# A change to a kernel

A Trainium2 kernel in Tile for eight cores. Each change is traced through the code before it is run; then its result is given, and at the end why.

## The inputs

From the reference program:

~~~python
kernel_name = 'mk_adj_preln_d2_adj_r2_426c06'
_drawn_inputs = setup_float32
def setup_float32(seed: int=0):
    np.random.seed(seed)
    _w = jnp.asarray
    def _rec_inputs():
        import jax
        import jax.numpy as jnp
        _gk = jax.random.key(0)
        x = -0.000929 + 1 * jax.random.normal(jax.random.fold_in(_gk, 1), (8192, 64), jnp.float32)
        _a = jax.random.bernoulli(jax.random.fold_in(_gk, 2), 0.000244141, (8192, 8192))
        _a = jnp.logical_or(_a, jnp.eye(8192, dtype=bool))
        _af = _a.astype(jnp.float32)
        _af = _af * jax.random.uniform(jax.random.fold_in(_gk, 3), (8192, 8192), jnp.float32, 0.05, 1)
        adj = _af
        return (x, adj)
    x, adj = _rec_inputs()
    def _L0_gnn_setup():
        import jax, jax.numpy as jnp
        import numpy as np
        HOP = 2
        N = 8192
        HIDDEN = 64
        key = jax.random.key(0)
        k1, k2, k3 = jax.random.split(key, 3)
        user_embs = jax.random.normal(k1, (N, HIDDEN), dtype=jnp.float32)
        adj = jax.random.uniform(k2, (N, N), dtype=jnp.float32)
        limit = float(np.sqrt(6.0 / (2 * HIDDEN + HIDDEN)))
        W = jax.random.uniform(k3, (HOP, 2 * HIDDEN, HIDDEN), dtype=jnp.float32, minval=-limit, maxval=limit)
        return {'user_embs': user_embs, 'adj': adj, 'W': W}
    _L0_gnn_all = _L0_gnn_setup()
    _L0_gnn_in = {k: v for k, v in _L0_gnn_all.items() if k in ('W',)}
    del _L0_gnn_all
    def _L1_gnn_setup():
        import jax, jax.numpy as jnp
        import numpy as np
        N = 8192
        NFEAT = 64
        NHID = 64
        key = jax.random.key(0)
        k1, k2, k3, k4 = jax.random.split(key, 4)
        x = jax.random.normal(k1, (N, NFEAT), dtype=jnp.float32)
        adj_matrix = jax.random.uniform(k2, (N, N), dtype=jnp.float32)
        degree_norm = jax.random.uniform(k3, (N, 1), dtype=jnp.float32)
        W = jax.random.normal(k4, (NFEAT, NHID), dtype=jnp.float32) / np.sqrt(NFEAT)
        b = jnp.zeros((NHID,), dtype=jnp.float32)
        return {'x': x, 'adj_matrix': adj_matrix, 'degree_norm': degree_norm, 'W': W, 'b': b}
    _L1_gnn_all = _L1_gnn_setup()
    _L1_gnn_in = {k: v for k, v in _L1_gnn_all.items() if k in ('W', 'b')}
    del _L1_gnn_all
    return {'x': x, 'adj': adj, 'L0_gnn_W': _L0_gnn_in['W'], 'L1_gnn_W': _L1_gnn_in['W'], 'L1_gnn_b': _L1_gnn_in['b']}
def setup_float32(seed=0):
    import zlib
    import numpy as np
    out = dict(_drawn_inputs(seed))
    spreads = {'L1_gnn_b': (0.0, 0.1)}
    factors = {}
    for name, (base, spread) in spreads.items():
        noise = np.random.default_rng([zlib.crc32(name.encode()), seed]).standard_normal(out[name].shape)
        drawn = base * np.exp(spread * noise) if base else spread * noise
        out[name] = jnp.asarray(drawn.astype(out[name].dtype))
    for name, factor in factors.items():
        out[name] = (out[name] * factor).astype(out[name].dtype)
    return out
def setup_inputs():
    return {k: jnp.asarray(v).astype(jnp.bfloat16) for k, v in setup_float32(0).items()}
~~~

## The kernel

This version passes the check below.

~~~python
import concourse.bass as bass
import concourse.tile as tile
from concourse import mybir
from concourse.masks import make_identity
BF = mybir.dt.bfloat16
FP = mybir.dt.float32
ALU = mybir.AluOpType
ACT = mybir.ActivationFunctionType
ENG = mybir.EngineType
GROUPS = [list(range(8))]
EPS = 1e-5
ZSCALE = 3.4e38
ZVAL = 1.1283791671
NSG = 3
ROUND = 12582912.0
def input_shard_spec():
    return {}
def kernel(tc, ins, outs):
    nc = tc.nc
    x, adj, W0, W1, bias = (ins[k] for k in ("x", "adj", "L0_gnn_W", "L1_gnn_W", "L1_gnn_b"))
    out = outs[0]
    pid_sp = nc.sync.partition_id()
    adj_v = adj[:, :].rearrange("(q i s) (b f) -> s b i q f", i=32, s=64, b=4)
    x_v = x[:, :].rearrange("(p s) f -> p s f", s=64)
    out_v = out[:, :].rearrange("(p r s) f -> p r s f", r=8, s=8)
    with (
        tc.sbuf_pool(name="const", bufs=1) as const,
        tc.sbuf_pool(name="big", bufs=1) as big,
        tc.sbuf_pool(name="work", bufs=2) as work,
        tc.psum_pool(name="hop", bufs=4) as hop,
        tc.psum_pool(name="misc", bufs=2) as misc,
    ):
        Y1 = const.tile([128, 8, 512], BF, name="Y1")
        Y2A = const.tile([128, 8, 192], BF, name="Y2A")
        Y2 = {i: const.tile([128, 8, 64], BF, name="Y2_%d" % i) for i in range(5, 8)}
        Y2B = const.tile([128, 8, 128], BF, name="Y2B")
        stages = [const.tile([128, 2048], BF, name="st_%d" % i) for i in range(7)]
        nst = [0]
        pieces = ((0, 1), (1, 2), (2, 4), (4, 6), (6, 8))
        H3 = [Y1[:].rearrange("p r f -> p (r f)")[:, 512 * a:512 * b].rearrange("p (r f) -> p r f", r=8)
              for a, b in pieces]
        G = [stages[i][:].rearrange("p (r f) -> p r f", r=8) for i in range(2)]
        dests = [Y1[:], Y2A[:], Y2B[:]] + [y[:] for y in Y2.values()] + H3 + G
        xo = const.tile([128, 8, 64], BF, name="xo")
        nc.sync.dma_start(out=xo[:], in_=x_v[:, bass.ds(pid_sp * 8, 8), :])
        wl = const.tile([128, 5, 64], BF, name="wl")
        for hh in range(2):
            sl = slice(64 * hh, 64 * hh + 64)
            nc.gpsimd.dma_start(out=wl[sl, 0:4, :], in_=W0[:, :, :].rearrange("k (u f) m -> f (k u) m", f=64))
            nc.gpsimd.dma_start(out=wl[sl, 4, :], in_=W1[:, :])
        brow = const.tile([1, 2, 64], BF, name="brow")
        for hh in range(2):
            nc.gpsimd.dma_start(out=brow[:, hh, :], in_=bias[None, :])
        ident = const.tile([128, 128], BF, name="ident")
        mhalf = const.tile([128, 8], FP, name="mhalf")
        nc.gpsimd.memset(mhalf[:], -0.5)
        warm = const.tile([128, 2], FP, name="warm")
        nc.scalar.activation(warm[:, 0:1], mhalf[:, 0:1], ACT.Derivative_Erf)
        make_identity(nc, ident[:])
        ones = const.tile([128, 128], BF, name="ones")
        nc.gpsimd.memset(ones[:], 1.0)
        identf = const.tile([128, 128], FP, name="identf")
        make_identity(nc, identf[:])
        selq = const.tile([128, 32], FP, name="selq")
        for b in range(4):
            nc.gpsimd.tensor_copy(selq[32 * b:32 * b + 32, :], identf[32 * b:32 * b + 32, 32 * b:32 * b + 32])
        BD = const.tile([128, 5, 128], BF, name="BD")
        nc.gpsimd.memset(BD[:], 0.0)
        for hh in range(2):
            sl = slice(64 * hh, 64 * hh + 64)
            nc.scalar.copy(BD[sl, 0:5, sl], wl[sl, :, :])
        W0T, WL = BD[:, 0, :], BD[:, 4, :]
        AT = big.tile([128, 8, 32, 256], BF, name="AT")
        AT32 = AT[:].bitcast(FP)
        with (
            tc.collective(replica_groups=GROUPS, shared_outs=dests, sems=16) as cc,
            tc.manual_schedule(engines={ENG.PE, ENG.DVE, ENG.Activation, ENG.Pool}),
        ):
            S_Y1, S_Y2, S_H3, S_G = cc.sems[0], cc.sems[1:6], cc.sems[6:11], cc.sems[11:16]
            def exchange(dst, src, sem):
                inc = cc.remote_dma_broadcast_einops(dst, src, remote_sem=sem, repeat="R p f -> S p R f")
                cc.wait_inc(sem, inc, acquire=[dst])
            def load(s, q):
                st = stages[nst[0] % 7]
                nst[0] += 1
                nc.sync.dma_start(
                    out=st[:], in_=adj_v[bass.ds(pid_sp * 8 + s, 1), :, :, q, :].rearrange("o b i f -> (o b) i f"))
                return st
            dact = const.tile([128, 4, 8], FP, name="dact")
            nc.gpsimd.memset(dact[:], 0.0)
            def transpose(st, s, q):
                nc.vector.transpose(
                    out=AT32[:, (s % 2) * 4 + s // 2, :, 32 * q:32 * q + 32],
                    in_=st[:].bitcast(FP).rearrange("p (j J) -> p J j", J=32),
                )
            dzero = const.tile([128, 4, 8], FP, name="dzero")
            nc.gpsimd.memset(dzero[:], 2048.0 * ZVAL)
            def count_zeros(st, s, q):
                sg = work.tile([128, 2048], BF, tag="sg", name="sg", bufs=NSG)
                nc.scalar.activation(sg[:], st[:], ACT.Derivative_Erf, scale=ZSCALE, accum_out=dzero[:, q, s:s + 1])
            def count_act(st, s, q):
                sg = work.tile([128, 2048], BF, tag="sg", name="sg", bufs=NSG)
                nc.scalar.activation(sg[:], st[:], ACT.Sign)
                yield
                nc.scalar.activation(sg[:], sg[:], ACT.Square, accum_out=dact[:, q, s:s + 1])
            def count_dve(st, s, q):
                nc.vector.tensor_scalar(st[:], st[:], 0.0, 0.0, ALU.not_equal, ALU.add, accum_out=dact[:, q, s:s + 1])
            def hop_block(pt, Y, lo, sp, s, start, stop, col=None):
                col = s % 2 if col is None else col
                sl = slice(64 * col, 64 * col + 64)
                for R in range(8):
                    c = 8 * R + sp
                    nc.tensor.matmul(
                        pt[:, sl], AT[:, (s % 2) * 4 + s // 2, c // 2, c % 2::2], Y[:, R, lo:lo + 64],
                        start=start and R == 0, stop=stop and R == 7, skip_group_check=True)
            pre = const.tile([128, 8, 64], FP, name="pre")
            cpad = [const.tile([128, 2, 64], BF, name="cpad_%d" % i) for i in range(2)]
            def ln_stats(src, n, dt):
                st6 = work.tile([128, n, 6], FP, tag="ln6_%d" % n, name="ln6", bufs=4 if n < 8 else 1)
                mv = work.tile([128, n, 2], FP, tag="lnmv_%d" % n, name="lnmv", bufs=4 if n < 8 else 1)
                for i in range(n):
                    nc.vector.bn_stats(st6[:, i, :], src[:, i, :])
                for i in range(n):
                    nc.vector.bn_aggr(mv[:, i, :], st6[:, i, :])
                if n == 8:
                    cen = pre
                elif n == 1:
                    cen = cpad.pop(0)
                else:
                    cen = work.tile([128, n, 64], dt, tag="lnc_%d" % n, name="lnc", bufs=3)
                for i in range(n):
                    nc.vector.tensor_scalar(cen[:, i, :], src[:, i, :], mv[:, i, 0:1], 0.0, ALU.subtract, ALU.max)
                ve = work.tile([128, n], FP, tag="lnve_%d" % n, name="lnve", bufs=4 if n < 8 else 1)
                nc.vector.tensor_scalar(ve[:], mv[:, :, 1], EPS, None, ALU.add)
                rs = work.tile([128, n], FP, tag="lnrs_%d" % n, name="lnrs", bufs=4 if n < 8 else 1)
                nc.gpsimd.tensor_tensor(rs[:], ve[:], mhalf[:, 0:n], ALU.pow)
                return cen, rs
            h0 = const.tile([128, 8, 64], BF, name="h0")
            cen0, rs0 = ln_stats(xo, 8, FP)
            sts = {(0, q): load(0, q) for q in range(4)}
            transpose(sts[0, 0], 0, 0)
            transpose(sts[0, 1], 0, 1)
            for i in range(8):
                nc.vector.tensor_scalar(h0[:, i, :], cen0[:, i, :], rs0[:, i:i + 1], None, ALU.mult)
            h0T = const.tile([128, 4, 128], BF, name="h0T")
            ps = misc.tile([128, 512], BF, tag="m", name="ps_t")
            for t in range(4):
                nc.tensor.transpose(ps[:, t * 128:(t + 1) * 128], h0[:, 2 * t:2 * t + 2, :], ident[:])
            nc.scalar.copy(h0T[:].rearrange("p a b -> p (a b)"), ps[:])
            ps = misc.tile([128, 512], FP, tag="m", name="ps_y")
            for t in range(4):
                nc.tensor.matmul(ps[:, t * 128:(t + 1) * 128], h0T[:, t, :], W0T, start=True, stop=True)
            y1 = const.tile([128, 512], BF, name="y1")
            nc.scalar.copy(y1[:], ps[:])
            exchange(Y1[:], y1[:], S_Y1)
            ps = misc.tile([128, 64], FP, tag="m", name="ps_br")
            nc.tensor.matmul(ps[:], ones[0:1, :], brow[:, 0, :], start=True, stop=True)
            brep = const.tile([128, 64], FP, name="brep")
            nc.scalar.copy(brep[:], ps[:])
            x1 = const.tile([128, 4, 128], BF, name="x1")
            nc.gpsimd.memset(x1[:], 0.0)
            for c in cpad:
                nc.gpsimd.memset(c[:], 0.0)
            x1T = const.tile([128, 4, 128], BF, name="x1T")
            nc.gpsimd.memset(x1T[:], 0.0)
            y2 = const.tile([128, 8, 64], BF, name="y2")
            pt2 = [hop.tile([128, 128], FP, tag="hop", name="hop2") for _ in range(4)]
            acc1 = []
            def hop1(s):
                t, half = s // 2, s % 2
                sl = slice(64 * half, 64 * half + 64)
                if s in (0, 3):
                    acc1.append(hop.tile([128, 192], FP, tag="h1a", name="h1a", bufs=1))
                if s < 5:
                    pt = acc1[s // 3][:, 64 * (s % 3):64 * (s % 3) + 64]
                else:
                    pt = hop.tile([128, 64], FP, tag="hop1", name="hop1", bufs=1)[:]
                nc.tensor.matmul(pt, h0T[:, t, :], BD[:, 1, sl], start=s in (0, 3, 5, 6, 7), stop=False,
                                 skip_group_check=True)
                for c in range(64):
                    R, sp = c // 8, c % 8
                    nc.tensor.matmul(
                        pt, AT[:, half * 4 + t, c // 2, c % 2::2], Y1[:, R, 64 * sp:64 * sp + 64],
                        start=False, stop=(c == 63 and s in (2, 4, 5, 6, 7)), skip_group_check=True)
                return pt
            def post_batch(lo, hi, Y, sem):
                n, t0 = hi - lo, lo // 2
                ts = range(t0, (hi + 1) // 2)
                nc.scalar.activation(x1[:].rearrange("p a b -> p (a b)")[:, 64 * lo:64 * hi],
                                     acc1[lo // 3][:, 0:64 * n], ACT.Tanh)
                ps = misc.tile([128, 256], BF, tag="m", name="ps_x1")
                for t in ts:
                    nc.tensor.transpose(ps[:, 128 * (t - t0):128 * (t - t0) + 128], x1[:, t, :], ident[:])
                yield
                nc.scalar.copy(x1T[:, t0:t0 + len(ts), :].rearrange("p a b -> p (a b)"), ps[:, 0:128 * len(ts)])
                ps = misc.tile([128, 256], FP, tag="m", name="ps_y2")
                for t in ts:
                    a, b = max(lo, 2 * t), min(hi, 2 * t + 2)
                    nc.tensor.matmul(ps[:, 64 * (a - lo):64 * (b - lo)], x1T[:, t, :],
                                     BD[:, 2, 64 * (a - 2 * t):64 * (b - 2 * t)], start=t == t0,
                                     stop=t == ts[-1], skip_group_check=True)
                ya = y2[:, lo:hi, :].rearrange("p a b -> p (a b)")
                nc.scalar.copy(ya, ps[:, 0:64 * n])
                exchange(Y[:], ya, sem)
            def post1(s, pt):
                t, half = s // 2, s % 2
                sl = slice(64 * half, 64 * half + 64)
                nc.scalar.activation(x1[:, t, sl], pt, ACT.Tanh)
                ps = misc.tile([128, 128], BF, tag="m", name="ps_x1")
                nc.tensor.transpose(ps[:], x1[:, t, :], ident[:])
                yield
                nc.scalar.copy(x1T[sl, t, :], ps[sl, :])
                ps = misc.tile([128, 64], FP, tag="m", name="ps_y2")
                nc.tensor.matmul(ps[:], x1T[:, t, :], BD[:, 2, sl], start=True, stop=True)
                nc.scalar.copy(y2[:, s, :], ps[:])
                exchange(Y2[s][:], y2[:, s, :], S_Y2[s - 3])
            def hop2(sp, s, stop=False):
                Y, lo = (Y2A, 64 * sp) if sp < 3 else (Y2B, 64 * (sp - 3)) if sp < 5 else (Y2[sp], 0)
                hop_block(pt2[s // 2], Y, lo, sp, s, sp == 0 and s % 2 == 0, stop)
            def residual2(s):
                sl = slice(64 * (s % 2), 64 * (s % 2) + 64)
                nc.tensor.matmul(pt2[s // 2][:, sl], x1T[:, s // 2, :], BD[:, 3, sl], start=False, stop=False,
                                 skip_group_check=True)
            fill = []
            def run(n=99):
                while fill and n > 0:
                    hop2(*fill.pop(0))
                    n -= 1
            late = {
                3: [(sp, s) for s in range(4) for sp in range(3)],
                4: [(sp, 4) for sp in range(3)],
                5: [(sp, 5) for sp in range(3)] + [(sp, s) for sp in (3, 4) for s in range(6)],
                6: [(sp, 6) for sp in range(5)] + [(5, s) for s in range(7)],
            }
            ZEROS = {(s, q) for s in range(4) for q in range(3)} | {(4, 0)}
            SIGNS = {(5, 1), (5, 2), (5, 3), (6, 0)}
            COUNTS = {(s, 3) for s in range(4)} | {(4, 1)}
            squares = []
            GATE = {}
            gate = const.tile([1, 1], BF, name="gate")
            pend = None
            for s in range(8):
                for q in range(4):
                    if (s, q) in GATE:
                        nc.sync.dma_start(out=gate[:], in_=y2[0:1, GATE[s, q], 0:1])
                    if (s, q) not in sts:
                        sts[s, q] = load(s, q)
                    st = sts[s, q]
                    if s > 0 or q >= 2:
                        transpose(st, s, q)
                    if (s, q) in ZEROS:
                        count_zeros(st, s, q)
                        if (s, q) in ((3, 0), (4, 0)):
                            nc.scalar.activation(warm[:, 1:2], mhalf[:, 0:1], ACT.Tanh)
                    elif (s, q) in COUNTS:
                        count_dve(st, s, q)
                    elif (s, q) == (6, 0):
                        next(squares.pop(0), None)
                    elif (s, q) in SIGNS:
                        squares.append(count_act(st, s, q))
                        next(squares[-1])
                    if (s, q) == (4, 3):
                        count_dve(sts[4, 2], 4, 2)
                    if (s, q) == (5, 1):
                        count_dve(sts[4, 3], 4, 3)
                    if (s, q) == (5, 3):
                        count_dve(sts[5, 0], 5, 0)
                    if q == 0 and pend is not None:
                        run(2)
                        next(pend)
                        run(2)
                        next(pend, None)
                        pend = None
                        if s == 6:
                            squares.append(count_act(st, s, q))
                            next(squares[-1])
                            next(squares.pop(0), None)
                        while s == 7 and squares:
                            next(squares.pop(0), None)
                    if q == 0:
                        run(4 if s == 4 else 99)
                pt = hop1(s)
                if s == 2:
                    pend = post_batch(0, 3, Y2A, S_Y2[0])
                elif s == 4:
                    pend = post_batch(3, 5, Y2B, S_Y2[1])
                elif s > 4:
                    pend = post1(s, pt)
                fill += late.get(s, [])
            for q in range(4):
                count_dve(sts[7, q], 7, q)
            hop2(6, 0)
            next(pend)
            hop2(6, 1)
            hop2(6, 2)
            for _ in pend:
                pass
            assert not squares
            for s in range(3, 7):
                hop2(6, s)
            for s in range(8):
                residual2(s)
            hop2(0, 7)
            xn = const.tile([128, 8, 64], FP, name="xn")
            zz = const.tile([128, 8, 64], BF, name="zz")
            base = const.tile([128, 8, 64], FP, name="base")
            x2s = y1[:].rearrange("p (a b) -> p a b", a=8)
            def x2_tanh(a, b):
                c = 64 * (a % 2)
                nc.scalar.activation(x2s[:, a:b, :].rearrange("p a b -> p (a b)"),
                                     pt2[a // 2][:, c:c + 64 * (b - a)], ACT.Tanh)
            def x2_stats(a, b):
                nc.vector.tensor_tensor(xn[:, a:b, :], x2s[:, a:b, :], xo[:, a:b, :], ALU.add)
                return ln_stats(xn[:, a:b, :], b - a, BF)
            def z_block(k, cen, rs):
                a, b = pieces[k]
                n = 64 * (b - a)
                pc = hop.tile([128, 128], BF, tag="hop1", name="ps_c", bufs=1)
                nc.tensor.transpose(pc[:], cen[:].rearrange("p a b -> p (a b)"), ident[:])
                cT = work.tile([128, 128], BF, tag="cT", name="cT")
                nc.scalar.copy(cT[:], pc[:])
                yield
                ps = misc.tile([128, 128], FP, tag="m", name="ps_z")
                nc.tensor.matmul(ps[:, 0:n], cT[:], WL[:, 0:n], start=True, stop=True)
                for z in range(b - a):
                    nc.scalar.mul(zz[:, a + z, :], ps[:, 64 * z:64 * z + 64], rs[:, z:z + 1])
                exchange(H3[k], zz[:, a:b, :].rearrange("p a b -> p (a b)"), S_H3[k])
                yield
                for z in range(b - a):
                    nc.scalar.mul(base[:, a + z, :], ps[:, 64 * z:64 * z + 64], rs[:, z:z + 1])
            pt3 = []
            def hop3(sp, s, stop=False):
                k = next(i for i, (a, b) in enumerate(pieces) if a <= sp < b)
                hop_block(pt3[s % 4], H3[k], 64 * (sp - pieces[k][0]), sp, s, sp == 0 and s < 4, stop, s // 4)
            def hop3_rest(s):
                for sp in range(3, 8):
                    hop3(sp, s, stop=(sp == 7 and s >= 4))
            hop2(7, 0)
            x2_tanh(0, 1)
            hop2(1, 7)
            hop2(2, 7)
            hop2(7, 1, stop=True)
            x2_tanh(1, 2)
            z0 = z_block(0, *x2_stats(0, 1))
            hop2(3, 7)
            hop2(4, 7)
            next(z0)
            hop2(7, 2)
            hop2(7, 3, stop=True)
            x2_tanh(2, 4)
            next(z0)
            z1 = z_block(1, *x2_stats(1, 2))
            hop2(5, 7)
            next(z1)
            next(z0, None)
            hop2(7, 4)
            hop2(7, 5, stop=True)
            x2_tanh(4, 6)
            next(z1)
            z2 = z_block(2, *x2_stats(2, 4))
            hop2(6, 7)
            hop2(7, 6)
            next(z2)
            next(z1, None)
            hop2(7, 7, stop=True)
            x2_tanh(6, 8)
            pt3.extend(hop.tile([128, 128], FP, tag="hop", name="hop3") for _ in range(4))
            hop3(0, 0)
            next(z2)
            z3 = z_block(3, *x2_stats(4, 6))
            z4 = z_block(4, *x2_stats(6, 8))
            hop3(0, 1)
            hop3(0, 2)
            next(z3)
            next(z2, None)
            hop3(0, 3)
            hop3(0, 4)
            next(z3)
            hop3(0, 5)
            hop3(0, 6)
            next(z4)
            next(z3, None)
            hop3(0, 7)
            hop3(1, 0)
            next(z4)
            next(z4, None)
            for q in range(1, 4):
                count_dve(sts[6, q], 6, q)
            rnd = work.tile([128, 4, 8], FP, tag="rnd", name="rnd", bufs=1)
            nc.vector.tensor_scalar(rnd[:], dzero[:], 1.0 / ZVAL, ROUND, ALU.mult, ALU.add)
            nc.vector.tensor_scalar(rnd[:], rnd[:], -1.0, ROUND + 2048.0, ALU.mult, ALU.add)
            nc.vector.tensor_tensor(dact[:], dact[:], rnd[:], ALU.add)
            nc.vector.tensor_tensor(base[:], base[:], brep[:].unsqueeze(1).to_broadcast([128, 8, 64]), ALU.add)
            for s in range(1, 8):
                hop3(1, s)
            for s in range(7):
                hop3(2, s)
            hop3(2, 7)
            dn = misc.tile([128, 8], FP, tag="m", name="ps_dn")
            for q in range(4):
                nc.tensor.matmul(dn[32 * q:32 * q + 32, :], selq[:], dact[:, q, :],
                                 start=True, stop=True, skip_group_check=True)
            for sp in range(3, 6):
                hop3(sp, 0)
            hop3(6, 0)
            hop3(7, 0)
            dnat = const.tile([128, 8], FP, name="dnat")
            nc.vector.tensor_scalar(dnat[:], dn[:], 1.0, None, ALU.max)
            nc.gpsimd.tensor_tensor(dnat[:], dnat[:], mhalf[:], ALU.pow)
            nc.vector.tensor_scalar(dnat[:], dnat[:], -1.0, None, ALU.mult)
            og = const.tile([128, 8, 64], BF, name="og")
            for t in range(4):
                for s in (2 * t, 2 * t + 1):
                    if s > 0:
                        hop3_rest(s)
                    col = 64 * (s // 4)
                    nc.vector.scalar_tensor_tensor(
                        pre[:, s, :], pt3[s % 4][:, col:col + 64], dnat[:, s:s + 1], base[:, s, :], ALU.mult, ALU.add)
                    nc.vector.scalar_tensor_tensor(og[:, s, :], pre[:, s, :], 0.0, xn[:, s, :], ALU.max, ALU.add)
                    if t == 3:
                        lo = 64 * (s - 4)
                        exchange(G[1][:, :, lo:lo + 64], og[:, s, :], S_G[s - 3])
                if t < 3:
                    exchange(G[t // 2][:, :, 128 * (t % 2):128 * (t % 2) + 128],
                             og[:, 2 * t:2 * t + 2, :].rearrange("p a b -> p (a b)"), S_G[t])
                if t % 2 == 1:
                    nc.sync.dma_start(
                        out=out_v[:, :, 2 * t - 2:2 * t + 2, :].rearrange("p r s f -> p r (s f)"), in_=G[t // 2])
~~~

## The check

Each version is built for the chip and then run in the instruction-level simulator with its race detector on. The run must end, and the outputs must be finite and agree with the reference within bounds. A version can fail by a data race, a semaphore race, a deadlock, NaN or inf, wrong values, a read of memory that it has not written, or a refusal by the build. The simulator fills memory that was never written with NaN and refuses most reads of bytes that still belong to an earlier tile. Tile gives a tile its slot at its first write; tiles of one tag take their slots in the order in which the code first writes them, while other ready work may be reordered; a deadlock over slots is found when the kernel is built.

## Change 1, to the kernel above

~~~diff
--- before.py
+++ after.py
@@ -96,10 +96,10 @@
             dzero = const.tile([128, 4, 8], FP, name="dzero")
             nc.gpsimd.memset(dzero[:], 2048.0 * ZVAL)
             def count_zeros(st, s, q):
-                sg = work.tile([128, 2048], BF, tag="sg", name="sg", bufs=NSG)
+                sg = work.tile([128, 2048], mybir.dt.int8, tag="sg", name="sg", bufs=NSG)
                 nc.scalar.activation(sg[:], st[:], ACT.Derivative_Erf, scale=ZSCALE, accum_out=dzero[:, q, s:s + 1])
             def count_act(st, s, q):
-                sg = work.tile([128, 2048], BF, tag="sg", name="sg", bufs=NSG)
+                sg = work.tile([128, 2048], mybir.dt.int8, tag="sg", name="sg", bufs=NSG)
                 nc.scalar.activation(sg[:], st[:], ACT.Sign)
                 yield
                 nc.scalar.activation(sg[:], sg[:], ACT.Square, accum_out=dact[:, q, s:s + 1])
@@ -233,16 +233,12 @@
                 6: [(sp, 6) for sp in range(5)] + [(5, s) for s in range(7)],
             }
             ZEROS = {(s, q) for s in range(4) for q in range(3)} | {(4, 0)}
-            SIGNS = {(5, 1), (5, 2), (5, 3), (6, 0)}
+            SIGNS = {(5, 1), (5, 2), (5, 3)}
             COUNTS = {(s, 3) for s in range(4)} | {(4, 1)}
             squares = []
-            GATE = {}
-            gate = const.tile([1, 1], BF, name="gate")
             pend = None
             for s in range(8):
                 for q in range(4):
-                    if (s, q) in GATE:
-                        nc.sync.dma_start(out=gate[:], in_=y2[0:1, GATE[s, q], 0:1])
                     if (s, q) not in sts:
                         sts[s, q] = load(s, q)
                     st = sts[s, q]
@@ -254,8 +250,6 @@
                             nc.scalar.activation(warm[:, 1:2], mhalf[:, 0:1], ACT.Tanh)
                     elif (s, q) in COUNTS:
                         count_dve(st, s, q)
-                    elif (s, q) == (6, 0):
-                        next(squares.pop(0), None)
                     elif (s, q) in SIGNS:
                         squares.append(count_act(st, s, q))
                         next(squares[-1])
@@ -274,6 +268,7 @@
                         if s == 6:
                             squares.append(count_act(st, s, q))
                             next(squares[-1])
+                            next(squares.pop(0), None)
                             next(squares.pop(0), None)
                         while s == 7 and squares:
                             next(squares.pop(0), None)
~~~

### Trace

1. The hunks, in order.
 - Hunk 1: the `sg` tile of `count_zeros` and of `count_act` becomes int8 instead of BF. The tag `"sg"`, the shape [128, 2048] and `bufs=NSG` (3) stay.
 - Hunk 2: `(6, 0)` leaves `SIGNS`. `GATE`, the `gate` tile and the gated DMA go.
 - Hunk 3: the branch `elif (s, q) == (6, 0): next(squares.pop(0), None)` goes.
 - Hunk 4: in the `if s == 6:` block a second `next(squares.pop(0), None)` follows the first. Both stand after `squares.append(count_act(st, s, q))` and `next(squares[-1])`.

2. Hunk 1, `count_zeros`: does an int8 output damage the count? `accum_out=dzero[:, q, s:s + 1]` is an FP tile. The Trainium skill's page on ScalarE activation tables says the accumulator output adds the fp32 results along the free dim, so the sum comes before any narrowing of `sg`. The kernel's numbers agree: `rnd` divides by ZVAL = 1.1283791671 and rounds. A bf16 summand near 1.125 over about 2047 zeros would give 2302.9 / 1.12838 = 2040.9, about 6 off. The unrounded fp32 sum is what the code depends on. `sg` itself is never read here, so an int8 1 in place of 1.128 harms nothing.

3. Hunk 1, `count_act`: Sign gives 0 or 1 for the non-negative adjacency, exact in int8. Square then reads int8 0 or 1, and its output 0 or 1 fits too. In-place use keeps each element at its own address, and the dtype is the same in both instructions. SBUF takes a 1-byte dtype at any start, and `sg` is an SBUF tile. No PSUM write is involved, so the 4-byte rule for PSUM writes does not apply. All users of tag `"sg"` are 2048 bytes per partition now, half of before, so space shrinks by 3 × 2048 bytes.

4. Hunk 2: is a gated DMA lost that anything relied on? `GATE = {}` is empty, so `(s, q) in GATE` was never true and no DMA was issued. `gate` had no other user. No instruction of the program is lost.

5. Hunk 2 with hunk 3: does (6, 0) get counted at all? With the branch removed and (6, 0) absent from `ZEROS`, `COUNTS` and `SIGNS`, the elif chain does nothing there. The count is still made by `squares.append(count_act(st, s, q))` in the `s == 6` block, where `st = sts[6, 0]`. That block is entered because `pend` was set to `post1(5, pt)` at the end of s = 5. So `dact[:, 0, 6]` is still written, provided the Square is issued.

6. The list by hand in the new code.
 - (5, 1): append, Sign(51). squares = [51].
 - (5, 2): append, Sign(52). squares = [51, 52].
 - (5, 3): append, Sign(53). squares = [51, 52, 53].
 - (6, 0): the chain does nothing. In the pend block `run(2)`, `next(pend)`, `run(2)`, `next(pend, None)`, then append, Sign(60), squares = [51, 52, 53, 60].
 - Then pop: Square(51). Pop: Square(52). squares = [53, 60].
 - (7, 0): the `while` loop issues Square(53) and Square(60). The list is empty, so `assert not squares` holds.
 The Python generators end cleanly, because each final `next` has the default None. No count is lost in the list.

7. The slots of tag `"sg"` by hand. `count_zeros` ends at (4, 0), each tile with one access, so all three slots become free before s = 5. Sign(51), Sign(52), Sign(53) take the three. Each tile is still to be read and rewritten by its own Square, so it can be released only after that Square.

8. Question: where does Sign(60) get its slot? `sg = work.tile([128, 2048], mybir.dt.int8, tag="sg", name="sg", bufs=NSG)` with NSG = 3 makes it the fourth tile live. In the version before, the removed branch issued Square(51) at (6, 0) ahead of Sign(60), so 52, 53 and 60 were live: three tiles for three slots. Now the first Square after Sign(53) is Square(51), and it stands one statement after Sign(60). Sign(60) is a first write, so it must wait for a release of 51, 52 or 53. The Squares of all three come later in the code: 51 and 52 right behind it, 53 at s = 7.

9. Could Square(51) move ahead of Sign(60)? Square(51) needs no slot and its inputs are ready, so a free scheduler could take it first. But all this sits inside `tc.manual_schedule(engines={ENG.PE, ENG.DVE, ENG.Activation, ENG.Pool})`, and both are `nc.scalar.activation` on the Activation engine, which is named in that set. Its order is the code's order. The Trainium skill's PSUM page also states that the ScalarE queue is strict FIFO. Sign(60) waits for the release of tile 51, that release waits for Square(51), and Square(51) is behind Sign(60) on the same engine. The ring is closed.

10. Does another engine release a slot? `sg` is written and read only by `nc.scalar.activation`; no DVE, Pool or DMA instruction touches it. `count_dve` works on `st` in place. Halving the bytes does not add a slot either, since `bufs=3` counts slots and not bytes.

11. Remaining places. The stage of (5, 1) is read by Sign(51) as before, since only the Squares moved and they read `sg`. The stage of (6, 0) is read by `transpose` and by Sign(60) as before. `dact` is read after all these counts. No remote semaphore is touched by the diff.

12. Weighing. The int8 scratch is harmless to the counts, the GATE removal is empty, and the Square of (5, 1) moved behind the Sign of (6, 0) asks for four live `sg` tiles out of three slots on an engine held in code order. This does not depend on timing, so the build's slot search should report it before any run. The remaining doubt is whether the manual schedule would still let Square(51) pass Sign(60). The forecast is a deadlock over slots.

Verdict before the run: it deadlocks (chance of passing: 13 in 100).

### Result

The version deadlocked.

~~~text
concourse.bass_interp.DeadlockException: Deadlock detected!
Tile sg_910 (needed by I-911, InstActivation from kernel.py::103) is waiting for a slot of tag 'sg' (without tag= or offset=, a tile's tag is its name) of pool 'work' (bufs=3); all of that tag's slots are held by sg_789, sg_794, sg_798.
If the tiles on a line above must be live at the same time, raise bufs= for their tag or give some of them another tag.
Core 0, ins I-912, InstActivation from kernel.py::105 deadlocked waiting for instruction I-911, InstActivation from kernel.py::103 to start in instruction I-912
Core 0, ins I-913, InstActivation from kernel.py::105 deadlocked waiting for instruction I-912, InstActivation from kernel.py::105 to start in instruction I-913
Core 0, ins I-1092, InstActivation from kernel.py::208 deadlocked waiting for instruction I-913, InstActivation from kernel.py::105 to start in instruction I-1092
Core 0, ins I-1094, InstMatmult from kernel.py::210 deadlocked waiting for instruction I-1092, InstActivation from kernel.py::208 to complete in instruction I-1094
Core 0, ins I-1095, InstMatmult from kernel.py::113 deadlocked waiting for instruction I-1094, InstMatmult from kernel.py::210 to start in instruction I-1095
Core 0, ins I-1096, InstMatmult from kernel.py::113 deadlocked waiting for instruction I-1095, InstMatmult from kernel.py::113 to start in instruction I-1096
Core 0, ins I-1097, InstMatmult from kernel.py::113 deadlocked waiting for instruction I-1096, InstMatmult from kernel.py::113 to start in instruction I-1097
Core 0, ins I-1100, InstMatmult from kernel.py::113 deadlocked waiting for instruction I-1099, InstMatmult from
~~~

## Trying a fix

Steps 8 and 9 found it: I-911 at line 103 is the Sign of (6, 0), `sg_789`, `sg_794` and `sg_798` belong to the three earlier Signs, and I-912 at line 105 is the first Square. One Square must precede that Sign. The message is cut.

~~~diff
--- before.py
+++ after.py
@@ -267,7 +267,7 @@
                         pend = None
                         if s == 6:
+                            next(squares.pop(0), None)
                             squares.append(count_act(st, s, q))
                             next(squares[-1])
-                            next(squares.pop(0), None)
                             next(squares.pop(0), None)
                         while s == 7 and squares:
~~~

Square(51) now precedes Sign(60), so its slot is released and only the tiles of 52, 53 and 60 are live, three for `bufs=3`. Square(52) follows, and s = 7 empties the list with 53 and 60. No tile or semaphore is added. The deadlock hid how the int8 `sg` runs: if the accumulator took the narrowed 1 instead of 1.128, the zero counts would be wrong. The fp32 accumulation argues against that, so a pass is likely. Chance of passing: 86 in 100.

The patched version passed the check.

The run confirms that one Square ahead of the Sign of (6, 0) frees the slot it needs, and that the int8 `sg` keeps the simulator's outputs within bounds; the patched version was not run on a chip. The patch cures the fault. It gives up only the change's placing of both pops behind that Sign; the order in code is the only thing altered. The other place to mend is `NSG`, as the message suggests: with `bufs=4` the Sign of (6, 0) would have a slot of its own, and four int8 tiles of 2048 bytes per partition take less than the three BF tiles of 4096 bytes did. That was not run.

## Why change 1 failed

A first write waits for a slot, and on an engine held in code order by `tc.manual_schedule` the last use that releases that slot must stand ahead of it. The rule comes from the message and the code. Before the change the branch `elif (s, q) == (6, 0)` protected these lines: its pop issued a Square before the fourth Sign, so three slots were enough.

On a chip. The build stops while the instructions are being ordered, so no program exists and nothing reaches a chip.

The trace in hindsight. The forecast was right. Steps 7 to 9 decided it, and they hold. The result settles the doubt left in step 12, whether the Square of (5, 1) could pass the Sign of (6, 0): it could not. Steps 2 and 3, that the int8 scratch leaves the counts right, are borne out in the simulator by the patched version, which keeps int8. No second fault showed.

To carry over. When a change moves the last use of a pooled tile behind the first write of a later tile of the same tag, on an engine under `manual_schedule`, count the live tiles at that write against `bufs`.
